# A change to a kernel

A Trainium2 kernel in raw Bass. Each change is traced through the code before it is run; then its result is given, and at the end why.

## The kernel

This version passes the check below. Parts that the changes do not touch are left out, as marked.

~~~python
from contextlib import ExitStack
import numpy as np
import concourse.bass as bass
from concourse import mybir
F32 = mybir.dt.float32
BF16 = mybir.dt.bfloat16
I32 = mybir.dt.int32
I16 = mybir.dt.int16
ALU = mybir.AluOpType
ACT = mybir.ActivationFunctionType
AX = mybir.AxisListType
P = 128
TILES = 5
EDGES = P * TILES
WIN = 32
WIN_BITS = 5
PARTS = 3
PICK = PARTS * WIN
TERMS = 6
SLOTS = 4
AHEAD = SLOTS - 1
PAIR = 2
GB = 7
LB = 2
STRIDE = 12
SLACK = 8
LATE = 16384
EPS = 1e-5
START = SLOTS
NUMBERS = 6
PREP = 12
BEYOND_STEPS = 9
def gnn_kernel(nc, x, src_t, dst_t, dst, eattr_t, w_node, w_node_t, w_e1, b_e1, w_e2, b_e2,
               wa1, ba1, wa2, ba2, bias, ln_g, ln_b, ident, ones, window_row, part_mask, ones_bf, first_node, out):
    N, C = x.shape
    L = w_node.shape[0]
    E = dst.shape[0]
    S = E // EDGES
    ROUNDS = S // SLOTS
    T = E // P
    BLOCKS = -(-N // P)
    GROUPS = BLOCKS // GB
    LGROUPS = BLOCKS // LB
    ROWS = LB * P
    LATEST = latest(S, N)
    LOOPED = len(looped(S, N))
    NPAD = BLOCKS * P
    FULL = N // P
    REST = N - FULL * P
    assert S * EDGES == E and S == ROUNDS * SLOTS + 1 and S % 5 == 0 and GROUPS * GB == BLOCKS
    assert GROUPS % 2 == 0 and BLOCKS % LB == 0 and ROUNDS * SLOTS % STRIDE == 0 and N + LATE < 1 << 15
    assert REST > 0 and WIN == 1 << WIN_BITS
    SP_ROWS = S // 5
    COPIES = S + AHEAD
    AFTER = list(range(LOOPED, LGROUPS))
    TURNS = [LGROUPS - len(AFTER) // 2, len(AFTER) // 2]
    A = eattr_t.shape[0]
    MSG = TILES * 3 * C
    ACC = max(NPAD, 8200 + T)
    HALF = ACC // 2
    ATTR = TERMS * A
    K = PICK + ATTR + PARTS
    BOTTOM = slice(PICK, P)
    SPLIT = 625 if (A * E // P) % 625 == 0 else A * E // P // 15
    SPLITS = A * E // P // SPLIT
    BLANK = BLOCKS // (SPLITS - 1)
    assert SPLITS * SPLIT * P == A * E and SPLITS % 2 == 1 and BLANK * (SPLITS - 1) == BLOCKS and 6 * SPLIT <= SLOTS * MSG and K <= P and PICK % 32 == 0
    ctx = ExitStack()
    with ctx:
        sb = lambda name, shape, dt=F32: ctx.enter_context(nc.sbuf_tensor(name, shape, dt))
        ps = lambda name, shape: ctx.enter_context(nc.psum_tensor(name, shape, F32))
        sem = lambda name: ctx.enter_context(nc.semaphore(name))
        dram = lambda name, shape, dt=F32: nc.dram_tensor(name, shape, dt, kind="Internal").ap()
        table = dram("gather_table", [2 * NPAD, 2 * C])
        ptable = dram("p_table", [L * NPAD, PARTS, C], BF16)
        attr_d = dram("attr_parts", [PARTS, A * E], BF16)
        rel_d = dram("dst_minus_base", [S, EDGES], I16)
        number_d = dram("supertile_numbers", [NUMBERS, S])
        acc = sb("acc", [P, ACC])
        h = sb("h", [P, BLOCKS, C])
        src_all = sb("src_all", [P, T + AHEAD * TILES], I32)
        rel_all = sb("rel_all", [P, T])
        base_i = sb("base_i", [1, S], I32)
        add_base = sb("add_base", [1, S + AHEAD], I32)
        start_i = sb("start_i", [1, S], I32)
# ... lines 86 to 109 left out
        msg = [msg_all[:, k * MSG:(k + 1) * MSG].rearrange("p (j f) -> p j f", j=TILES)
               for k in range(SLOTS)]
        rel_ring = sb("rel_ring", [PICK, SLOTS * EDGES], I16)
        rel = [rel_ring[:, k * EDGES:(k + 1) * EDGES] for k in range(SLOTS)]
        left_ring = sb("left_ring", [P, SLOTS * EDGES], BF16)
        left = [left_ring[:, k * EDGES:(k + 1) * EDGES] for k in range(SLOTS)]
        right = sb("right", [P, SLOTS, 2 * C], BF16)
        ain = msg_all[:, 0:2 * SPLIT].rearrange("p (u n) -> p u n", u=2)
        alow = msg_all[:, 2 * SPLIT:3 * SPLIT]
        apart = msg_all[:, 3 * SPLIT:6 * SPLIT].bitcast(BF16).rearrange("p (u t n) -> p u t n", u=2, t=PARTS)
        z = sb("z", [P, TILES, C])
        zw = sb("zw", [P, TILES, C])
        logit = sb("logit", [P, 2, TILES])
        a = sb("a", [P, 2, TILES])
# ... lines 124 to 173 left out
        s_gat = [sem(f"gathered{k}") for k in range(SLOTS)]
# ... lines 175 to 184 left out
        s_sc = sem("messages_summed")
# ... lines 186 to 203 left out
        s_lw = [sem(f"new_tables_written{u}") for u in range(2)]
        s_xg = [sem(f"x_group_landed{u}") for u in range(2)]
        s_o = sem("output_group_ready")
        s_out = [sem(f"output_written{u}") for u in range(2)]
        s_blank = sem("odd_layers_table_blank")
        s_src = sem("src_landed")
        s_lp = [sem(f"new_p_table_written{u}") for u in range(2)]
        s_cur = sem(
"layer_constants_ready")
        block = ctx.enter_context(nc.Block())
        W_DMAS = 16 * (9 + 3 * L)
        LOADS = 16 * (2 + PARTS)
        PAIR_LOADS = 16 * (1 + PAIR + PARTS)
        IN_DMAS = 4 + SLOTS + 2 + 2 * TERMS + PARTS
        ASTEPS, BSTEPS, TSTEPS = 4, 5, 5
        LSTEPS = 5
        def done(l, s):
            return l * S + s + (START + 1)
        def freed(l, s, ring):
            return l * S + s + (START + 1 - ring)
        def uses(l, i, k):
            return l * (ROUNDS + (k == 0)) + i
        def pair_landed(l, i, k):
            p = k // PAIR
            whole = ROUNDS * PAIR_LOADS + (LOADS if p == 0 else 0)
            alone = isinstance(i, int) and i == ROUNDS
            return l * whole + i * PAIR_LOADS + (LOADS if alone else PAIR_LOADS)
        def mark(eng):
            eng.sem_inc(s_mark, 1)
        def supertiles(eng, stages, nodes=(), between=None):
            last = S - 1 + max((lag for lag, _ in stages), default=0)
            def rounds(i, first):
                for k in range(SLOTS):
                    for lag, body in stages:
                        body(i + (k - lag) // SLOTS, i * SLOTS + (k - lag), (k - lag) % SLOTS)
                    if first is not None:
                        g, r = first
                        for at, body in nodes:
                            if at == r * SLOTS + k:
                                body(g - LATEST, 0, g - LATEST, g * STRIDE - 1)
            for n in [*range(SLOTS)]:
                for lag, body in stages:
                    if n >= lag:
                        body(0, n - lag, n - lag)
            per = STRIDE // SLOTS
            plain = min(LATEST * per, ROUNDS) if nodes else ROUNDS
            with eng.Fori(1, plain) as i:
                rounds(i, None)
            if nodes and LOOPED:
                with eng.Fori(LATEST, LATEST + LOOPED - 1) as g:
                    for r in range(per):
                        rounds(g * per + r, (g, r))
                for r in range(per):
                    rounds((LATEST + LOOPED - 1) * per + r, (LATEST + LOOPED - 1, r))
            for n in range(ROUNDS * SLOTS, last + 1):
                for lag, body in stages:
                    if n - lag < S:
                        body((n - lag) // SLOTS, n - lag, (n - lag) % SLOTS)
            if between is not None:
                between()
            turns = sorted((STRIDE * (e // 2 * 2) + at + e % 2, e, order) for e in range(len(AFTER))
                           for order, (at, _) in enumerate(nodes))
            for _, e, order in turns:
                nodes[order][1](AFTER[e], e % 2, e // 2 + (LOOPED if e % 2 == 0 else 0), S - 1)
        def first_groups(eng, *stages):
            last = GROUPS - 1 + max(lag for lag, _ in stages)
            peel = -(-max(lag for lag, _ in stages) // 2) * 2
# ... lines 271 to 282 left out
        def first_transpose_bank(u):
            return (upd_ps, out_ps)[u]
        def group_done(l, q):
            return l * LGROUPS + q + 2
        def group_freed(l, q, u):
            return l * LGROUPS + q + (1 - u)
        def composite(l):
            return upd_ps[0:C, l // 2, (l % 2) * 2 * C:(l % 2 + 1) * 2 * C]
        def update_bank(u):
            return (upd_ps, out_ps)[u][:, 0, :]
        def transpose_bank(u):
            return (upd_ps, out_ps)[u][0:C, 1, 0:ROWS]
        def acc_group(q):
            return acc[:, bass.ds(q * ROWS, ROWS)]
        def h_group(q):
            return h[:, bass.ds(q * LB, LB), :]
        def beyond_total(eng):
            return eng.value_load(total_i[0:1, 0:1], min_val=0, max_val=S * BLOCKS * (P // WIN))
        def beyond(eng, l, body, total=None, after=None):
            mark(eng)
            if total is None:
                total = beyond_total(eng)
            with eng.If(total > 0):
                with eng.Fori(0, S) as s:
                    more = eng.value_load(more_i[0:1, bass.ds(s, 1)], min_val=0, max_val=BLOCKS * (P // WIN))
                    with eng.If(more > 0):
                        first = eng.value_load(first_i[0:1, bass.ds(s, 1)], min_val=0,
                                               max_val=S * BLOCKS * (P // WIN))
                        with eng.Fori(0, more) as v:
                            body(s, v, l * total + first + v)
                        eng.nop()
                    eng.nop()
                if after is not None:
                    after()
                eng.nop()
            eng.nop()
        rel_row = rel_d.rearrange("(o s) n -> o (s n)", o=1)
        attr_rows = attr_d.rearrange("t (a e) -> (t a) e", a=A)
        def edge_loads(eng, s, k, many, landed):
            width = many * EDGES
            ring = slice(k * EDGES, k * EDGES + width)
            eng.dma_start(rel_ring[:, ring], rel_row[:, bass.ds(s * EDGES, width)].to_broadcast([PICK, width])).then_inc(landed, 16)
            at = PICK
            for parts in range(PARTS, 0, -1):
                eng.dma_start(left_ring[at:at + parts * A, ring],
                              attr_rows[0:parts * A, bass.ds(s * EDGES, width)]).then_inc(landed, 16)
                at += parts * A
        def tab_view():
            return zr_ps[:, :, :].rearrange("p b (u f) -> p (b u) f", u=2)
        def zr_tile(par, j): return zr_ps[:, 2 * par + j // 4, (j % 4) * 2 * C:(j % 4 + 1) * 2 * C]
        def zr_all(par): return zr_ps[:, 2 * par:2 * par + 2, :].rearrange("p b (j f) -> p (b j) f", j=4)
        def z_part(par): return zr_all(par)[:, 0:TILES, 0:C]
        def r_part(par): return zr_all(par)[:, 0:TILES, C:2 * C]
        def dst_flat(): return acc[0:SP_ROWS, 0:5 * EDGES].bitcast(I32)
        def st_rel(): return acc[0:SP_ROWS, 3200:3200 + 5 * EDGES // 2].bitcast(I16)
        def number(r): return acc[0:SP_ROWS, 4800:4800 + NUMBERS * 5].rearrange("p (r n) -> p r n", n=5)[:, r, :]
        def numbers(): return acc[0:SP_ROWS, 4800:4800 + NUMBERS * 5].rearrange("p (r n) -> p r n", n=5)
        def st_base(): return acc[0:SP_ROWS, 4840:4845]
        def st_top(): return acc[0:SP_ROWS, 4845:4850]
        def st_first(): return acc[0:SP_ROWS, 4850:4855]
        def st_next(): return acc[0:SP_ROWS, 4855:4860]
        def off_all(): return acc[:, 5000:5000 + S]
        def number_row(r): return acc[0:1, 5640 + (r - 2) * S:5640 + (r - 1) * S]
        def dst_cols(): return acc[:, 8200:8200 + T].bitcast(I32)
        wa2_c, bias_c, g_c, b_c = (cur[:, n * C:(n + 1) * C] for n in range(4))
        ba2_c, floor_c, row_c = (cur[:, 4 * C + n:4 * C + n + 1] for n in range(3))
        @block.sync
        def _(sp):
            flat_in = eattr_t.rearrange("a e -> (a e)").rearrange("(p n) -> p n", p=P)
            flat_out = attr_d.rearrange("t (p n) -> p t n", p=P)
            sp.dma_start(dst_flat(), dst.rearrange("(p n) -> p n", p=SP_ROWS)).then_inc(s_dst, 16)
            sp.dma_start(st_first(), first_node.rearrange("(p n) -> p n", p=SP_ROWS)).then_inc(s_dst, 16)
            for u in range(2):
                sp.dma_start(ain[:, u, :], flat_in[:, u * SPLIT:(u + 1) * SPLIT]).then_inc(s_ai[u], 16)
# ... lines 357 to 360 left out
            for k in range(SLOTS):
                sp.dma_start(left[k][PICK + ATTR:K, :], ones_bf[0:PARTS, :]).then_inc(s_in, 16)
            sp.dma_start(pidx[:, :], window_row).then_inc(s_in, 16)
            def split_io(c, u, more, piece):
                sp.wait_ge(s_as_, 4 * c + 5)
                mark(sp)
                sp.dma_start(flat_out[:, :, bass.ds(c * SPLIT, SPLIT)], apart[:, u, :, :]).then_inc(s_ao[u], 16)
                if more:
                    sp.dma_start(ain[:, u, :], flat_in[:, bass.ds(c * SPLIT + 2 * SPLIT, SPLIT)]).then_inc(s_ai[u], 16)
                if piece:
                    sp.dma_start(table[bass.ds(NPAD + c * BLANK * P, BLANK * P)].rearrange("(b p) f -> p b f", p=P),
                                 zeros[:, 0:2 * C].unsqueeze(1).to_broadcast([P, BLANK, 2 * C])).then_inc(s_blank, 16)
            split_io(0, 0, True, True)
            sp.dma_start(src_all[:, 0:T], src_t).then_inc(s_src, 16)
            sp.wait_ge(s_base_w, 32)
            sp.dma_start(off_all(), number_d[0].partition_broadcast(P)).then_inc(s_base_r, 16)
            sp.dma_start(start_off[:, :], number_d[1].partition_broadcast(P)).then_inc(s_base_r, 16)
            sp.dma_start(acc[0:1, 5640:5640 + (NUMBERS - 2) * S], number_d[2:NUMBERS].rearrange("r n -> (r n)").unsqueeze(0)).then_inc(s_base_r, 16)
            split_io(1, 1, True, True)
            with sp.Fori(1, SPLITS // 2 - 1) as c2:
                for u in range(2):
# ... lines 382 to 384 left out
            split_io(SPLITS - 1, 0, False, False)
            for u in range(2):
                sp.wait_ge(s_ao[u], 16 * ((SPLITS + 1 - u) // 2) + 16)
            for u in range(2):
                sp.wait_ge(s_tw[u], GROUPS * 16 + 32)
            sp.wait_ge(s_prep, PREP)
            with sp.Fori(0, L) as l:
                for u in range(2):
                    sp.wait_ge(s_lp[u], l * TURNS[u] * 16 + 16)
                sp.wait_ge(s_acc, done(l, -1))
                mark(sp)
                def load_right(k, p_row, landed):
                    sp.dma_start(right[0:PICK, k, 0:C], ptable[bass.ds(p_row, WIN)].rearrange("n t c -> (n t) c")).then_inc(landed, 16)
                def window(s, v, c):
                    node = sp.value_load(start_i[0:1, bass.ds(s, 1)], min_val=0, max_val=N + WIN)
                    sp.wait_ge(s_bs, c * BEYOND_STEPS + 1)
                    row_ = nc.s_assert_within(node + v * WIN + l * NPAD, 0, L * NPAD - WIN)
                    edge_loads(sp, s, 0, 1, s_bd)
                    load_right(0, row_, s_bd)
# ... lines 404 to 406 left out
                round_rows = []
                def step(i, s, k):
                    alone = isinstance(i, int) and i == ROUNDS
                    if k % PAIR:
                        return
                    if k == 0:
                        _, bases = nc.values_load_multi_w_load_instructions(
                            base_i[0:1, bass.ds(s, 1 if alone else SLOTS)], engines=[mybir.EngineType.SP],
                            min_val=0, max_val=N - 1)
                        round_rows[:] = [nc.s_assert_within(base + l * NPAD, 0, L * NPAD - WIN) for base in bases]
                    width = 1 if alone else PAIR
                    sp.wait_ge(s_zr, freed(l, s + width - 1, SLOTS))
                    for n in range(width):
                        load_right(k + n, round_rows[k + n], s_ld[k // PAIR])
                supertiles(sp, [(0, step)])
            for u in range(2):
                sp.wait_ge(s_out[u], 16 + 16 * TURNS[u] + (16 if (len(AFTER) - 1) % 2 == u else 0))
        @block.gpsimd
        def _(pool):
            pool.memset(wraw[:, :, :], 0.0)
            pool.memset(wn[:, :, :], 0.0)
# ... lines 428 to 432 left out
            pool.memset(eps_c[:, :], EPS)
            for l in range(L):
                pool.memset(every[:, l, 4 * C + 1:4 * C + 2], 0.0 if l < L - 1 else -3.0e38)
                pool.memset(every[:, l, 4 * C + 2:4 * C + 3], float(l % 2 * NPAD))
            for l in range(L + 1):
                pool.memset(table_row[:, l:l + 1], float(l % 2 * NPAD))
            pool.iota(iota_w[:, :], pattern=[[1, WIN]], base=0, channel_multiplier=0,
                      allow_small_or_imprecise_dtypes=True).then_inc(s_const, 1)
            for u in range(2):
                pool.sem_inc(s_ao[u], 16)
                pool.sem_inc(s_tw[u], 32)
            pool.sem_inc(s_as_, 1)
            def split(out_parts, whole, low, chain, n):
                pool.tensor_copy(out_parts(0), whole).then_inc(chain, 1)
                pool.wait_ge(chain, n + 1)
                pool.tensor_tensor(low, whole, out_parts(0), ALU.subtract).then_inc(chain, 1)
                pool.wait_ge(chain, n + 2)
                mark(pool)
                pool.tensor_copy(out_parts(1), low).then_inc(chain, 1)
                pool.wait_ge(chain, n + 3)
                pool.tensor_tensor(out_parts(2), low, out_parts(1), ALU.subtract).then_inc(chain, 1)
            def split_chunk(c, i, u):
                pool.wait_ge(s_ai[u], 16 * i + 16)
                pool.wait_ge(s_ao[u], 16 * i + 16)
                pool.wait_ge(s_as_, 4 * c + 1)
                mark(pool)
                split(lambda t: apart[:, u, t, :], ain[:, u, :], alow[:, :], s_as_, 4 * c + 1)
# ... lines 460 to 470 left out
                pool.wait_ge(s_tw[u], GROUPS * 16 + 32)
            total = beyond_total(pool)
            with pool.Fori(0, L) as l:
                for u in range(2):
                    pool.wait_ge(s_lw[u], l * TURNS[u] * 16 + 16)
                mark(pool)
                def gather(k, landed, at=None):
                    at = k if at is None else at
                    for j in range(TILES):
                        pool.indirect_dma_start(
                            out=msg[k][:, j, 0:2 * C], out_offset=None, in_=table,
                            in_offset=bass.IndirectOffsetOnAxis(ap=idx[:, at, j:j + 1], axis=0)).then_inc(landed, 16)
                def window(s, v, c):
                    pool.wait_ge(s_bs, c * BEYOND_STEPS + 2)
                    mark(pool)
                    gather(0, s_bg, SLOTS)
                    pool.wait_ge(s_bg, 16 * TILES)
                    mark(pool)
                    pool.inc_swdge_sem([s_bg], [16 * TILES], mode="sub")
                    pool.sem_inc(s_br, 1)
                def beyond_done():
                    pool.wait_ge(s_bi, l + 1)
                beyond(pool, l, window, total, beyond_done)
                def step(i, s, k):
                    pool.wait_ge(s_idx, l * COPIES + s + 1)
                    pool.wait_ge(s_sc, freed(l, s, SLOTS))
                    mark(pool)
                    gather(k, s_gat[k])
                supertiles(pool, [(0, step)])
        @block.scalar
        def _(act):
            act.dma_start(mask[:, :], part_mask).then_inc(s_in, 16)
            act.dma_start(idn[:, :], ident).then_inc(s_in, 16)
            act.dma_start(hT[C:C + 1, 0, :], ones[0:1, 0:GB * P]).then_inc(s_in, 16)
            act.dma_start(hT[C:C + 1, 1, :], ones[0:1, 0:GB * P]).then_inc(s_in, 16)
            act.wait_ge(s_const, 1)
            for t in range(TERMS):
                rows = slice(PICK + t * A, PICK + (t + 1) * A)
                act.dma_start(wraw[rows, :, 0:C], wa1[:, 2 * C:2 * C + A, :].rearrange("l a c -> a l c")).then_inc(s_in, 16)
                act.dma_start(wraw[rows, :, C:2 * C], w_e1.rearrange("l a c -> a l c")).then_inc(s_in, 16)
            for t in range(PARTS):
# ... lines 512 to 524 left out
            for l in range(L):
                at = (l - 1) % L
                act.dma_start(wn[0:C, at, C:2 * C], w_node[l]).then_inc(s_w, 16)
                act.dma_start(wn[C:C + 1, at, 0:C], ba1[l:l + 1]).then_inc(s_w, 16)
                act.dma_start(wn[C:C + 1, at, C:2 * C], b_e2[l:l + 1]).then_inc(s_w, 16)
            act.wait_ge(s_fl, 10)
            act.dma_start(number_d.rearrange("r (p n) -> p r n", p=SP_ROWS), numbers()).then_inc(s_base_w, 16)
# ... lines 532 to 537 left out
            def first_hT(q, i, u):
                act.wait_ge(s_tr, q + 1)
                act.copy(hT[0:C, u, 0:512], first_transpose_bank(u)[0:C, 0, :])
                act.copy(hT[0:C, u, 512:GB * P], first_transpose_bank(u)[0:C, 1, 0:GB * P - 512]).then_inc(s_ht, 1)
            def first_root(q, i, u):
                act.wait_ge(s_ln0v, q + 1)
                act.activation(st[:, 2, :], st[:, 1, :], ACT.Sqrt, bias=eps_c[:, :], scale=1.0 / C).then_inc(s_ln0r, 1)
            def first_stage(q, i, u):
                act.wait_ge(s_ln0, (q + 1) * LSTEPS + 1)
                act.copy(hs[:, u, :, :], h[:, bass.ds(q * GB, GB), :]).then_inc(s_hs, 1)
            def first_rows(q, i, u):
                act.wait_ge(s_tab, q + 1)
                act.wait_ge(s_tw[u], i * 32 + 32)
                act.copy(tabs[:, u, :, :], tab_view()[:, 0:GB, 0:3 * C]).then_inc(s_tabs, 1)
            def first_store(q, i, u):
                rows = lambda t: t[bass.ds(q * (GB * P), GB * P)].rearrange("(b p) f -> p b f", p=P)
                act.wait_ge(s_pp, q * 4 + 5)
                act.dma_start(rows(table), tabs[:, u, :, 0:2 * C]).then_inc(s_tw[u], 16)
                act.dma_start(rows(ptable.rearrange("n t c -> n (t c)")),
                              pparts[:, u, :, :, :].rearrange("p b t c -> p b (t c)")).then_inc(s_tw[u], 16)
# ... lines 558 to 565 left out
            def index_rows(k, s, row):
                return act.activation(idx[:, k, :], src_all[:, bass.ds(s * TILES, TILES)], ACT.Identity, bias=row)
            def first_indices(l):
                for k in range(AHEAD):
                    index_rows(k, k, table_row[:, bass.ds(l, 1)]).then_inc(s_idx, 1)
            first_indices(0)
            with act.Fori(0, L) as l:
                act.wait_ge(s_acc, done(l, -1))
                act.wait_ge(s_cur, l + 1)
                def window(s, v, c):
                    act.wait_ge(s_bs, c * BEYOND_STEPS + 1)
                    index_rows(SLOTS, s, row_c).then_inc(s_bs, 1)
                    act.wait_ge(s_bs, c * BEYOND_STEPS + 4)
                    act.activation(msg[0][:, :, 2 * C:3 * C], r_part(0), ACT.Relu).then_inc(s_bs, 1)
                    act.wait_ge(s_bs, c * BEYOND_STEPS + 6)
                    act.activation(a[:, 0, :], logit[:, 0, :], ACT.Sigmoid, bias=ba2_c).then_inc(s_bs, 1)
                beyond(act, l, window)
                act.wait_ge(s_bi, l + 1)
                def lay_out(i, s, k):
                    act.wait_ge(s_zsum, freed(l, s, SLOTS))
                    index_rows(k, s, row_c).then_inc(s_idx, 1)
                def next_indices():
                    act.wait_ge(s_zsum, done(l, S - 1))
                    mark(act)
                    first_indices(l + 1)
                def pair_loads(s, k, many):
                    edge_loads(act, s, k, many, s_ld[k // PAIR])
                for k in range(0, SLOTS, PAIR):
                    pair_loads(k, k, PAIR)
                def next_pair(i, s, k):
                    ahead = SLOTS - 1
                    if k % PAIR == PAIR - 1 and not (isinstance(s, int) and s + ahead >= S):
                        many = 1 if isinstance(s, int) and s + ahead == S - 1 else PAIR
                        pair_loads(s + ahead, (k + ahead) % SLOTS, many)
                def take_r(i, s, k):
                    act.wait_ge(s_zr, done(l, s))
                    act.wait_ge(s_sc, freed(l, s, SLOTS))
                    act.activation(msg[k][:, :, 2 * C:3 * C], r_part(k % 2), ACT.Relu).then_inc(s_r, 1)
                def attention(i, s, k):
                    act.wait_ge(s_log, done(l, s))
                    act.wait_ge(s_ahot, freed(l, s, 2))
                    act.activation(a[:, k % 2, :], logit[:, k % 2, :], ACT.Sigmoid, bias=ba2_c).then_inc(s_a, 1)
                def indices(i, s, k):
                    n = k + AHEAD
                    lay_out(i + n // SLOTS, s + AHEAD, n % SLOTS)
                def stage_acc(q, u, v, s):
                    act.wait_ge(s_acc, done(l, s))
                    act.wait_ge(s_up, group_freed(l, q, u))
                    act.copy(accs[:, u, :], acc_group(q)).then_inc(s_as, 1)
                def load_x(q, u, v, s):
                    with act.If(l > L - 2):
                        act.wait_ge(s_o, q + (1 - u))
                        if isinstance(q, int) and q == LGROUPS - 1:
                            act.dma_start(xg[:, u, 0, :], x[FULL * P - P:FULL * P, :]).then_inc(s_xg[u], 16)
                            act.dma_start(xg[0:REST, u, 1, :], x[FULL * P:N, :]).then_inc(s_xg[u], 16)
                        else:
                            act.dma_start(xg[:, u, :, :], x[bass.ds(q * ROWS, ROWS)].rearrange("(b p) c -> p b c", p=P)).then_inc(s_xg[u], 16)
                    act.nop()
                def root(q, u, v, s):
                    act.wait_ge(s_var, l * LGROUPS + q + 1)
                    act.activation(pst[:, u, 2, :], pst[:, u, 1, :], ACT.Sqrt, bias=eps_c[:, :], scale=1.0 / C).then_inc(s_root, 1)
                def stage_h(q, u, v, s):
                    with act.If(l < L - 1):
                        act.wait_ge(s_ub, (l * LGROUPS + q + 1) * BSTEPS + 1)
                        act.wait_ge(s_ltr, group_freed(l, q, u))
                        act.copy(hs[:, u, 0:LB, :], h_group(q)).then_inc(s_lhs, 1)
                    act.nop()
                def take_hT(q, u, v, s):
                    with act.If(l < L - 1):
                        act.wait_ge(s_ltr, group_done(l, q))
                        act.wait_ge(s_ltp, group_freed(l, q, u))
                        act.copy(hT[0:C, u, 0:ROWS], transpose_bank(u)).then_inc(s_lht, 1)
                    act.nop()
# ... lines 639 to 674 left out
            def first_transposes(q, i, u):
                pe.wait_ge(s_hs, q + 1)
                mark(pe)
                for j in range(GB):
                    t = pe.transpose(first_transpose_bank(u)[0:C, j // 4, (j % 4) * P:(j % 4 + 1) * P], hs[:, u, j, :], idn[:, :])
                t.then_inc(s_tr, 1)
            def first_product(q, i, u):
                pe.wait_ge(s_ht, q + 1)
                pe.wait_ge(s_tabs, q + 1)
                for j in range(GB):
                    t = pe.matmul(tab_view()[:, j, 0:3 * C], hT[:, u, j * P:(j + 1) * P], wn[:, L - 1, :],
                                  start=True, stop=True)
                t.then_inc(s_tab, 1)
# ... lines 688 to 693 left out
                def zr_product(par, k):
                    for j in range(TILES):
                        t = pe.matmul(zr_tile(par, j), left[k][0:K, j * P:(j + 1) * P], right[0:K, k, :],
                                      start=True, stop=True)
                    return t
                def message_sum(par, k):
                    for j in range(TILES):
                        t = pe.matmul(out_ps[:, par, 0:WIN], msg[k][:, j, C:3 * C], ahot[:, par, j, :],
                                      start=(j == 0), stop=(j == TILES - 1))
                    return t
                def window(s, v, c):
                    pe.wait_ge(s_bs, c * BEYOND_STEPS + 3)
                    zr_product(0, 0).then_inc(s_bs, 1)
                    pe.wait_ge(s_bs, c * BEYOND_STEPS + 8)
                    message_sum(0, 0).then_inc(s_bs, 1)
                beyond(pe, l, window)
                pe.wait_ge(s_bi, l + 1)
                def products(i, s, k):
                    pe.wait_ge(s_ld[k // PAIR], pair_landed(l, i, k))
                    pe.wait_ge(s_pick, done(l, s))
                    pe.wait_ge(s_zsum, freed(l, s, 2))
                    pe.wait_ge(s_r, freed(l, s, 2))
                    zr_product(k % 2, k).then_inc(s_zr, 1)
                def sums(i, s, k):
                    pe.wait_ge(s_ahot, done(l, s))
                    pe.wait_ge(s_r, done(l, s))
                    pe.wait_ge(s_acc, freed(l, s, 2))
                    message_sum(k % 2, k).then_inc(s_sc, 1)
                def update_product(q, u, v, s):
                    pe.wait_ge(s_as, group_done(l, q))
                    for j in range(LB):
                        t = pe.matmul(update_bank(u)[:, j * C:(j + 1) * C], accs[:, u, j * P:(j + 1) * P],
                                      wo[:, bass.ds(l, 1), :], start=True, stop=True)
                    t.then_inc(s_up, 1)
# ... lines 728 to 743 left out
        def _(dve):
# ... lines 745 to 779 left out
            def squares(raw, sq, mid, stats, width, chain, n):
                dve.tensor_reduce(stats[:, 0, :], raw, axis=AX.X, op=ALU.add).then_inc(chain, 1)
                dve.wait_ge(chain, n + 1)
                dve.scalar_tensor_tensor(mid, stats[:, 0, :].unsqueeze(2).to_broadcast([P, width, C]), -1.0 / C,
                                         raw, ALU.mult, ALU.add).then_inc(chain, 1)
                dve.wait_ge(chain, n + 2)
                dve.tensor_tensor(sq, mid, mid, ALU.mult).then_inc(chain, 1)
                dve.wait_ge(chain, n + 3)
                return dve.tensor_reduce(stats[:, 1, :], sq, axis=AX.X, op=ALU.add)
# ... lines 789 to 803 left out
            def first_centre(q, i, u):
                n = q * LSTEPS + 1
                dve.wait_ge(s_ln0, n)
                squares(h[:, bass.ds(q * GB, GB), :], o1[:, :, :], o2[:, :, :], st, GB, s_ln0, n).then_inc(s_ln0v, 1)
            def first_h(q, i, u):
                n = q * LSTEPS + 1
                dve.wait_ge(s_ln0r, q + 1)
                dve.reciprocal(st[:, 3, :], st[:, 2, :]).then_inc(s_ln0, 1)
                dve.wait_ge(s_ln0, n + 4)
                dve.scalar_tensor_tensor(h[:, bass.ds(q * GB, GB), :], o2[:, :, :], 0.0,
                                         st[:, 3, :].unsqueeze(2).to_broadcast([P, GB, C]),
                                         ALU.max, ALU.mult).then_inc(s_ln0, 1)
            def p_parts(part, whole, low, chain, n):
                dve.wait_ge(chain, n)
                dve.tensor_copy(part(0), whole).then_inc(chain, 1)
                dve.wait_ge(chain, n + 1)
                dve.tensor_tensor(low, whole, part(0), ALU.subtract).then_inc(chain, 1)
                dve.wait_ge(chain, n + 2)
                dve.tensor_copy(part(1), low).then_inc(chain, 1)
                dve.wait_ge(chain, n + 3)
                dve.tensor_tensor(part(2), low, part(1), ALU.subtract).then_inc(chain, 1)
            def first_parts(q, i, u):
                dve.wait_ge(s_tabs, q + 2)
                p_parts(lambda t: pparts[:, u, :, t, :], tabs[:, u, :, 2 * C:3 * C], plow[:, :, :], s_pp, q * 4 + 1)
# ... lines 828 to 854 left out
            with dve.Fori(0, L) as l:
# ... lines 856 to 861 left out
                def window(s, v, c):
                    node = dve.value_load(start_i[0:1, bass.ds(s, 1)], min_val=0, max_val=N + WIN)
                    at = c * BEYOND_STEPS + 1
                    dve.wait_ge(s_bs, at + 1)
                    dve.wait_ge(s_bd, (c + 1) * LOADS)
                    dve.tensor_copy(woff[:, :], start_off[:, bass.ds(s, 1)])
# ... lines 868 to 877 left out
                    dve.tensor_tensor(hot[:, 0, :, :], iota_w[:, :].unsqueeze(1).to_broadcast([P, TILES, WIN]),
                                      drel[:, :].unsqueeze(2).to_broadcast([P, TILES, WIN]), ALU.is_equal).then_inc(s_bs, 1)
                    dve.wait_ge(s_bs, at + 4)
                    dve.wait_ge(s_br, c + 1)
                    dve.tensor_tensor(z[:, :, :], z_part(0), msg[0][:, :, 0:C], ALU.add)
# ... lines 883 to 886 left out
                    dve.tensor_reduce(logit[:, 0, :], zw[:, :, :], axis=AX.X, op=ALU.add).then_inc(s_bs, 1)
                    dve.wait_ge(s_bs, at + 6)
                    dve.tensor_tensor(ahot[:, 0, :, :], hot[:, 0, :, :],
                                      a[:, 0, :].unsqueeze(2).to_broadcast([P, TILES, WIN]), ALU.mult).then_inc(s_bs, 1)
                    dve.wait_ge(s_bs, at + 8)
                    row = nc.s_assert_within(node + v * WIN, 0, N - 1)
                    win = acc[:, bass.ds(row, WIN)]
                    dve.tensor_tensor(win, win, out_ps[:, 0, 0:WIN], ALU.add).then_inc(s_bs, 1)
                beyond(dve, l, window)
                dve.drain().then_inc(s_bi, 1)
                def window_pick(i, s, k):
                    dve.wait_ge(s_ld[k // PAIR], pair_landed(l, i, k))
                    dve.tensor_scalar(left[k][0:PICK, :], rel[k][:, :], pidx[0:PICK, :], None, ALU.is_equal).then_inc(s_pick, 1)
                def z_sum(i, s, k):
                    dve.wait_ge(s_r, done(l, s))
                    dve.wait_ge(s_gat[k], (uses(l, i, k) + 1) * (16 * TILES))
                    dve.tensor_tensor(z[:, :, :], z_part(k % 2), msg[k][:, :, 0:C], ALU.add).then_inc(s_zsum, 1)
                def edge_hot(i, s, k):
                    dve.wait_ge(s_ahot, freed(l, s, 2))
                    dve.tensor_tensor(hot[:, k % 2, :, :], iota_w[:, :].unsqueeze(1).to_broadcast([P, TILES, WIN]),
                                      rel_all[:, bass.ds(s * TILES, TILES)].unsqueeze(2).to_broadcast([P, TILES, WIN]),
                                      ALU.is_equal).then_inc(s_hot, 1)
                def z_weighted(i, s, k):
                    dve.wait_ge(s_zsum, done(l, s))
                    dve.wait_ge(s_log, freed(l, s, 1))
                    dve.scalar_tensor_tensor(zw[:, :, :], z[:, :, :], 0.0,
                                             wa2_c.unsqueeze(1).to_broadcast([P, TILES, C]),
                                             ALU.max, ALU.mult).then_inc(s_zw, 1)
                def logits(i, s, k):
                    dve.wait_ge(s_zw, done(l, s))
                    dve.tensor_reduce(logit[:, k % 2, :], zw[:, :, :], axis=AX.X, op=ALU.add).then_inc(s_log, 1)
                def hot_times_a(i, s, k):
                    dve.wait_ge(s_a, done(l, s))
                    dve.wait_ge(s_hot, done(l, s))
                    dve.tensor_tensor(ahot[:, k % 2, :, :], hot[:, k % 2, :, :],
                                      a[:, k % 2, :].unsqueeze(2).to_broadcast([P, TILES, WIN]), ALU.mult).then_inc(s_ahot, 1)
                round_bases = []
                def add(i, s, k):
                    alone = isinstance(s, int) and s == 0
                    if (k + 3) % SLOTS == 0 or alone:
                        _, bases = nc.values_load_multi_w_load_instructions(
                            add_base[0:1, bass.ds(s + AHEAD, 1 if alone else SLOTS)],
                            engines=[mybir.EngineType.DVE], min_val=0, max_val=N - 1)
                        round_bases[:] = bases
                    base = round_bases[0 if alone else (k + 3) % SLOTS]
                    dve.wait_ge(s_sc, done(l, s))
                    dve.wait_ge(s_acc, freed(l, s, 1))
                    win = acc[:, bass.ds(base, WIN)]
                    dve.tensor_tensor(win, win, out_ps[:, k % 2, 0:WIN], ALU.add).then_inc(s_acc, 1)
                gain = lambda t: t.unsqueeze(1).to_broadcast([P, LB, C])
                def centre(q, u, v, s):
                    dve.wait_ge(s_as, group_done(l, q))
                    dve.tensor_copy(acc_group(q), zeros[:, :]).then_inc(s_clear, 1)
                    dve.wait_ge(s_up, group_done(l, q))
                    dve.wait_ge(s_ub, (l * LGROUPS + q - u) * BSTEPS + 1)
                    n = (l * LGROUPS + q) * ASTEPS + 1
                    dve.wait_ge(s_ua, n)
                    dve.tensor_tensor(p1[:, u, :, :], update_bank(u)[:, 0:LB * C].rearrange("p (b c) -> p b c", c=C),
                                      gain(bias_c), ALU.add).then_inc(s_ua, 1)
                    dve.wait_ge(s_ua, n + 1)
                    squares(p1[:, u, :, :], p1[:, u, :, :], p2[:, u, :, :], pst[:, u, :, :], LB, s_ua, n + 1).then_inc(s_var, 1)
# ... lines 948 to 981 left out
def latest(supertiles, nodes):
    behind = 1
    while any(supertiles * (q + 1) * LB * P / nodes + SLACK > STRIDE * (q + behind)
              for q in looped(supertiles, nodes, behind)):
        behind += 1
    return behind
def looped(supertiles, nodes, behind=None):
    behind = behind or latest(supertiles, nodes)
    strides = (supertiles - 1) // STRIDE
    return range(max(0, min(strides - behind, -(-nodes // (LB * P)) - 1)))
def first_node(supertiles, nodes):
    behind, count = latest(supertiles, nodes), len(looped(supertiles, nodes))
    taken = np.clip(np.arange(supertiles) // STRIDE - behind + 1, 0, count)
    return (taken * LB * P).astype(np.float32)
_WEIGHTS = ["W_node", "W_e1", "b_e1", "W_e2", "b_e2", "Wa1", "ba1", "Wa2", "ba2", "bias", "ln_g", "ln_b"]
def part_mask(attrs):
    part = [j for j in range(PARTS) for _ in range((PARTS - j) * attrs)] + list(range(PARTS))
    m = np.zeros((P, PARTS), np.float32)
    m[np.arange(PICK, PICK + len(part)), part] = 1.0
    return m
def laid_out(inputs):
    keep = np.ascontiguousarray
    src, dst = np.asarray(inputs["src"]), np.asarray(inputs["dst"])
# ... lines 1005 to 1016 left out
        "ident_dram": np.eye(P, dtype=np.float32),
        "ones_dram": np.ones((1, GB * P), np.float32),
        "window_row_dram": (np.arange(P) // PARTS).astype(np.float32).reshape(P, 1),
        "part_mask_dram": part_mask(3),
        "ones_bf_dram": np.ones((PARTS, EDGES), mybir.dt.np(BF16)),
        "first_node_dram": first_node(dst.size // EDGES, inputs["x"].shape[0]),
    }
def kernel(**inputs):
    import concourse.bacc as _bacc
    from concourse.bass_utils import run_bass_kernel_spmd as _run
    arrays = laid_out(inputs)
    nc = _bacc.Bacc("TRN2", target_bir_lowering=False, num_devices=1)
    args = [nc.dram_tensor(k, a.shape, mybir.dt.from_np(a.dtype), kind="ExternalInput").ap() for k, a in arrays.items()]
    out = nc.dram_tensor("out_dram", arrays["x_dram"].shape, F32, kind="ExternalOutput").ap()
    gnn_kernel(nc, *args, out)
    return _run(nc, [arrays], core_ids=[0]).results[0]["out_dram"]
~~~

## The check

Each version is built for the chip and then run in the instruction-level simulator with its race detector on. The run must end, and the outputs must be finite and agree with the reference within bounds. A version can fail by a data race, a semaphore race, a deadlock, NaN or inf, wrong values, a read of memory that it has not written, or a refusal by the build. The simulator fills memory that was never written with NaN and refuses most reads of bytes that still belong to an earlier tile.

## Change 1, to the kernel above

~~~diff
--- before.py
+++ after.py
@@ -4,6 +4,7 @@
 from concourse import mybir
 F32 = mybir.dt.float32
 BF16 = mybir.dt.bfloat16
+U8 = mybir.dt.uint8
 I32 = mybir.dt.int32
 I16 = mybir.dt.int16
 ALU = mybir.AluOpType
@@ -30,13 +31,18 @@
 NUMBERS = 6
 PREP = 12
 BEYOND_STEPS = 9
+LOADED = 8
+STEP_ROWS = 16
+ROW_BYTES = 512
 def gnn_kernel(nc, x, src_t, dst_t, dst, eattr_t, w_node, w_node_t, w_e1, b_e1, w_e2, b_e2,
-               wa1, ba1, wa2, ba2, bias, ln_g, ln_b, ident, ones, window_row, part_mask, ones_bf, first_node, out):
+               wa1, ba1, wa2, ba2, bias, ln_g, ln_b, ident, ones, window_row, part_mask, ones_bf, first_node, src, out):
     N, C = x.shape
     L = w_node.shape[0]
     E = dst.shape[0]
     S = E // EDGES
     ROUNDS = S // SLOTS
+    PERIODS = ROUNDS * SLOTS // STRIDE
+    TURN = STRIDE // SLOTS
     T = E // P
     BLOCKS = -(-N // P)
     GROUPS = BLOCKS // GB
@@ -49,6 +55,7 @@
     REST = N - FULL * P
     assert S * EDGES == E and S == ROUNDS * SLOTS + 1 and S % 5 == 0 and GROUPS * GB == BLOCKS
     assert GROUPS % 2 == 0 and BLOCKS % LB == 0 and ROUNDS * SLOTS % STRIDE == 0 and N + LATE < 1 << 15
+    assert PERIODS == LATEST + LOOPED and LATEST > 1 and STEP_ROWS % LOADED == 0 and P // STEP_ROWS < STRIDE - 1 and ROW_BYTES == 8 * C
     assert REST > 0 and WIN == 1 << WIN_BITS
     SP_ROWS = S // 5
     COPIES = S + AHEAD
@@ -76,6 +83,7 @@
         attr_d = dram("attr_parts", [PARTS, A * E], BF16)
         rel_d = dram("dst_minus_base", [S, EDGES], I16)
         number_d = dram("supertile_numbers", [NUMBERS, S])
+        row_d = dram("single_row_offsets", [2, PERIODS + 1, P], I32)
         acc = sb("acc", [P, ACC])
         h = sb("h", [P, BLOCKS, C])
         src_all = sb("src_all", [P, T + AHEAD * TILES], I32)
@@ -114,6 +122,11 @@
         left_ring = sb("left_ring", [P, SLOTS * EDGES], BF16)
         left = [left_ring[:, k * EDGES:(k + 1) * EDGES] for k in range(SLOTS)]
         right = sb("right", [P, SLOTS, 2 * C], BF16)
+        staged = sb("staged", [P, 2 * C])
+        row_at = sb("row_at", [1, P], I32)
+        row_src = sb("row_src", [PERIODS + 1, P], I32)
+        row_off = sb("row_off", [PERIODS + 1, 2, P], I32)
+        half_byte = sb("half_byte", [P, 2])
         ain = msg_all[:, 0:2 * SPLIT].rearrange("p (u n) -> p u n", u=2)
         alow = msg_all[:, 2 * SPLIT:3 * SPLIT]
         apart = msg_all[:, 3 * SPLIT:6 * SPLIT].bitcast(BF16).rearrange("p (u t n) -> p u t n", u=2, t=PARTS)
@@ -208,6 +221,12 @@
         s_blank = sem("odd_layers_table_blank")
         s_src = sem("src_landed")
         s_lp = [sem(f"new_p_table_written{u}") for u in range(2)]
+        s_rsrc = sem("single_row_sources_landed")
+        s_roff = sem("single_row_offsets_made")
+        s_rofd = sem("single_row_offsets_written")
+        s_at = sem("single_row_offsets_landed")
+        s_one = sem("single_rows_landed")
+        s_tile = sem("single_row_tile_landed")
         s_cur = sem(
 "layer_constants_ready")
         block = ctx.enter_context(nc.Block())
@@ -230,34 +249,42 @@
             return l * whole + i * PAIR_LOADS + (LOADS if alone else PAIR_LOADS)
         def mark(eng):
             eng.sem_inc(s_mark, 1)
+        turn = []
+        def fetched(l, g, r):
+            own = STRIDE // SLOTS * 16 * TILES - 16
+            return l * (PERIODS * own) + g * own + (r + 1) * (16 * TILES) - (16 if r == TURN - 1 else 0)
         def supertiles(eng, stages, nodes=(), between=None):
             last = S - 1 + max((lag for lag, _ in stages), default=0)
-            def rounds(i, first):
+            def rounds(g, r, first):
+                i = g * TURN + r
                 for k in range(SLOTS):
                     for lag, body in stages:
+                        back = (k - lag) // SLOTS
+                        turn[:] = (g, r + back) if r + back >= 0 else (g - 1, r + back + TURN)
                         body(i + (k - lag) // SLOTS, i * SLOTS + (k - lag), (k - lag) % SLOTS)
-                    if first is not None:
-                        g, r = first
+                    if first:
                         for at, body in nodes:
                             if at == r * SLOTS + k:
                                 body(g - LATEST, 0, g - LATEST, g * STRIDE - 1)
             for n in [*range(SLOTS)]:
                 for lag, body in stages:
                     if n >= lag:
+                        turn[:] = (0, 0)
                         body(0, n - lag, n - lag)
-            per = STRIDE // SLOTS
-            plain = min(LATEST * per, ROUNDS) if nodes else ROUNDS
-            with eng.Fori(1, plain) as i:
-                rounds(i, None)
-            if nodes and LOOPED:
-                with eng.Fori(LATEST, LATEST + LOOPED - 1) as g:
-                    for r in range(per):
-                        rounds(g * per + r, (g, r))
-                for r in range(per):
-                    rounds((LATEST + LOOPED - 1) * per + r, (LATEST + LOOPED - 1, r))
+            for r in range(1, TURN):
+                rounds(0, r, False)
+            with eng.Fori(1, LATEST) as g:
+                for r in range(TURN):
+                    rounds(g, r, False)
+            with eng.Fori(LATEST, LATEST + LOOPED - 1) as g:
+                for r in range(TURN):
+                    rounds(g, r, True)
+            for r in range(TURN):
+                rounds(LATEST + LOOPED - 1, r, True)
             for n in range(ROUNDS * SLOTS, last + 1):
                 for lag, body in stages:
                     if n - lag < S:
+                        turn[:] = divmod((n - lag) // SLOTS, TURN)
                         body((n - lag) // SLOTS, n - lag, (n - lag) % SLOTS)
             if between is not None:
                 between()
@@ -372,6 +399,9 @@
                                  zeros[:, 0:2 * C].unsqueeze(1).to_broadcast([P, BLANK, 2 * C])).then_inc(s_blank, 16)
             split_io(0, 0, True, True)
             sp.dma_start(src_all[:, 0:T], src_t).then_inc(s_src, 16)
+            handed = src[0:PERIODS * STRIDE * EDGES].rearrange("(g m n) -> g m n", g=PERIODS, n=EDGES)[:, STRIDE - 1, EDGES - P:EDGES]
+            sp.dma_start(row_src[0:PERIODS, :], handed).then_inc(s_rsrc, 16)
+            sp.dma_start(row_src[PERIODS:PERIODS + 1, :], handed[0:1, :]).then_inc(s_rsrc, 16)
             sp.wait_ge(s_base_w, 32)
             sp.dma_start(off_all(), number_d[0].partition_broadcast(P)).then_inc(s_base_r, 16)
             sp.dma_start(start_off[:, :], number_d[1].partition_broadcast(P)).then_inc(s_base_r, 16)
@@ -388,9 +418,14 @@
             for u in range(2):
                 sp.wait_ge(s_tw[u], GROUPS * 16 + 32)
             sp.wait_ge(s_prep, PREP)
+            sp.wait_ge(s_rofd, 16)
+            mark(sp)
+            bytes_ = table.rearrange("n f -> (n f)").bitcast(U8).unsqueeze(0)
+            sp.sem_inc(s_tile, 16)
             with sp.Fori(0, L) as l:
                 for u in range(2):
                     sp.wait_ge(s_lp[u], l * TURNS[u] * 16 + 16)
+                    sp.wait_ge(s_lw[u], l * TURNS[u] * 16 + 16)
                 sp.wait_ge(s_acc, done(l, -1))
                 mark(sp)
                 def load_right(k, p_row, landed):
@@ -418,7 +453,38 @@
                     sp.wait_ge(s_zr, freed(l, s + width - 1, SLOTS))
                     for n in range(width):
                         load_right(k + n, round_rows[k + n], s_ld[k // PAIR])
-                supertiles(sp, [(0, step)])
+                def offsets(g):
+                    sp.dma_start(row_at[:, :], row_d[bass.ds(l & 1, 1), bass.ds(g, 1), :].rearrange("o g p -> (o g) p")).then_inc(s_at, 16)
+                def single_rows(g, n):
+                    if n == 0:
+                        sp.wait_ge(s_at, (l * (PERIODS + 1) + g) * 16 + 16)
+                        sp.wait_ge(s_tile, (l * PERIODS + g) * 16 + 16)
+                        mark(sp)
+                    for at in range(n * STEP_ROWS, (n + 1) * STEP_ROWS, LOADED):
+                        _, offs = nc.values_load_multi_w_load_instructions(
+                            row_at[0:1, at:at + LOADED], engines=[mybir.EngineType.SP], min_val=0,
+                            max_val=(2 * NPAD - 1) * ROW_BYTES,
+                            skip_runtime_bounds_check_because="the sources are nodes, as in the indices of the gathers")
+                        for j, off in enumerate(offs):
+                            sp.dma_start(staged[at + j:at + j + 1, :].bitcast(U8),
+                                         bytes_[:, bass.ds(off, ROW_BYTES)]).then_inc(s_one, 16)
+                def hand_over(g, s):
+                    sp.wait_ge(s_one, (l * PERIODS + g + 1) * (16 * P))
+                    sp.wait_ge(s_sc, freed(l, s, SLOTS))
+                    mark(sp)
+                    sp.dma_start(msg[SLOTS - 1][:, TILES - 1, 0:2 * C], staged[:, :]).then_inc(s_tile, 16)
+                offsets(0)
+                with sp.Fori(0, PERIODS) as g:
+                    for n in range(STRIDE):
+                        step(g * TURN + n // SLOTS, g * STRIDE + n, n % SLOTS)
+                        if n < P // STEP_ROWS:
+                            single_rows(g, n)
+                        if n == P // STEP_ROWS:
+                            offsets(g + 1)
+                    hand_over(g, g * STRIDE + STRIDE - 1)
+                step(ROUNDS, S - 1, 0)
+                sp.wait_ge(s_at, (l + 1) * ((PERIODS + 1) * 16))
+                mark(sp)
             for u in range(2):
                 sp.wait_ge(s_out[u], 16 + 16 * TURNS[u] + (16 if (len(AFTER) - 1) % 2 == u else 0))
         @block.gpsimd
@@ -436,6 +502,8 @@
                 pool.memset(every[:, l, 4 * C + 2:4 * C + 3], float(l % 2 * NPAD))
             for l in range(L + 1):
                 pool.memset(table_row[:, l:l + 1], float(l % 2 * NPAD))
+            for half in range(2):
+                pool.memset(half_byte[:, half:half + 1], float(half * NPAD * ROW_BYTES))
             pool.iota(iota_w[:, :], pattern=[[1, WIN]], base=0, channel_multiplier=0,
                       allow_small_or_imprecise_dtypes=True).then_inc(s_const, 1)
             for u in range(2):
@@ -474,9 +542,9 @@
                 for u in range(2):
                     pool.wait_ge(s_lw[u], l * TURNS[u] * 16 + 16)
                 mark(pool)
-                def gather(k, landed, at=None):
+                def gather(k, landed, at=None, tiles=TILES):
                     at = k if at is None else at
-                    for j in range(TILES):
+                    for j in range(tiles):
                         pool.indirect_dma_start(
                             out=msg[k][:, j, 0:2 * C], out_offset=None, in_=table,
                             in_offset=bass.IndirectOffsetOnAxis(ap=idx[:, at, j:j + 1], axis=0)).then_inc(landed, 16)
@@ -491,12 +559,15 @@
                 def beyond_done():
                     pool.wait_ge(s_bi, l + 1)
                 beyond(pool, l, window, total, beyond_done)
-                def step(i, s, k):
+                def step(s, k, tiles):
                     pool.wait_ge(s_idx, l * COPIES + s + 1)
                     pool.wait_ge(s_sc, freed(l, s, SLOTS))
                     mark(pool)
-                    gather(k, s_gat[k])
-                supertiles(pool, [(0, step)])
+                    gather(k, s_gat[k], tiles=tiles)
+                with pool.Fori(0, PERIODS) as g:
+                    for n in range(STRIDE):
+                        step(g * STRIDE + n, n % SLOTS, TILES - 1 if n == STRIDE - 1 else TILES)
+                step(S - 1, 0, TILES)
         @block.scalar
         def _(act):
             act.dma_start(mask[:, :], part_mask).then_inc(s_in, 16)
@@ -569,6 +640,12 @@
                 for k in range(AHEAD):
                     index_rows(k, k, table_row[:, bass.ds(l, 1)]).then_inc(s_idx, 1)
             first_indices(0)
+            act.wait_ge(s_rsrc, 32)
+            for half in range(2):
+                act.activation(row_off[:, half, :], row_src[:, :], ACT.Identity, bias=half_byte[0:PERIODS + 1, half:half + 1],
+                               scale=float(ROW_BYTES)).then_inc(s_roff, 1)
+            act.wait_ge(s_roff, 2)
+            act.dma_start(row_d.rearrange("h g p -> g h p"), row_off[:, :, :]).then_inc(s_rofd, 16)
             with act.Fori(0, L) as l:
                 act.wait_ge(s_acc, done(l, -1))
                 act.wait_ge(s_cur, l + 1)
@@ -899,7 +976,13 @@
                     dve.tensor_scalar(left[k][0:PICK, :], rel[k][:, :], pidx[0:PICK, :], None, ALU.is_equal).then_inc(s_pick, 1)
                 def z_sum(i, s, k):
                     dve.wait_ge(s_r, done(l, s))
-                    dve.wait_ge(s_gat[k], (uses(l, i, k) + 1) * (16 * TILES))
+                    if k == SLOTS - 1:
+                        g, r = turn
+                        dve.wait_ge(s_gat[k], fetched(l, g, r))
+                        if r == TURN - 1:
+                            dve.wait_ge(s_tile, (l * PERIODS + g) * 16 + 32)
+                    else:
+                        dve.wait_ge(s_gat[k], (uses(l, i, k) + 1) * (16 * TILES))
                     dve.tensor_tensor(z[:, :, :], z_part(k % 2), msg[k][:, :, 0:C], ALU.add).then_inc(s_zsum, 1)
                 def edge_hot(i, s, k):
                     dve.wait_ge(s_ahot, freed(l, s, 2))
@@ -1020,6 +1103,7 @@
         "part_mask_dram": part_mask(3),
         "ones_bf_dram": np.ones((PARTS, EDGES), mybir.dt.np(BF16)),
         "first_node_dram": first_node(dst.size // EDGES, inputs["x"].shape[0]),
+        "src_dram": keep(src),
     }
 def kernel(**inputs):
     import concourse.bacc as _bacc
~~~

### Trace

**Step 1. The hunks in order.**
- Constants: `U8`, `LOADED`=8, `STEP_ROWS`=16, `ROW_BYTES`=512, the argument `src`, `PERIODS`, `TURN`=3, and an assert.
- Memory: DRAM `row_d`; SBUF `staged`, `row_at`, `row_src`, `row_off`, `half_byte`.
- Semaphores: `s_rsrc`, `s_roff`, `s_rofd`, `s_at`, `s_one`, `s_tile`.
- `supertiles`: loops run over periods of 12 supertiles, and `turn` records (period, round). `fetched` is new.
- SP: loads `row_src`, waits on `s_rofd` and `s_lw`, and gets its own loop with `offsets`, `single_rows`, `hand_over`.
- Pool: memsets `half_byte`, and gathers 4 tiles instead of 5 at n=11.
- ACT: makes `row_off` and writes `row_d`.
- DVE: `z_sum` waits for `fetched` when k=3, and also for `s_tile` when r == TURN - 1.
- Host: `src_dram`.

**Step 2. Sizes and the assert.** S must be 12m+1 and a multiple of 5. The printed offsets (`5640 + 4*S` up to 8200, `SPLIT` 625) fit S=625, E=400000, ROUNDS=156, PERIODS=52. With N near 12500, BLOCKS=98 and LGROUPS=49. `latest`: 12.8(q+1)+8 against 12(q+b) needs 0.8q+20.8 <= 12b, so b=5 and LOOPED=min(47,48)=47. The sum is 52=PERIODS. Also 8 < 11 and 512=8*64, so the assert holds. The shapes themselves are inferred. Growth is about 2.5 KiB per partition; the total cannot be formed from the printed lines.

**Step 3. Does the reshaped `supertiles` visit the same work?** The prologue is n=0..3. Then `rounds(0, 1)` and `rounds(0, 2)` cover i=1,2; g=1..4 covers i=3..14; g=5..50 and the peeled g=51 cover i=15..155. Previously the plain loop was 1..14, with the same remainder, and nodes still run from g=LATEST.

New Python integers appear in i=1,2. Does an `isinstance` test misfire? `alone` in `add` needs s==0. Loads are made at k=1, and s=0 must already come from the prologue or `round_bases` would be empty, so no integer zero appears later. `next_pair` compares s+3 with 624 or 625, while s is below 12. `pair_landed` compares i with 156. All give the old result.

**Step 4. `turn` and `fetched`.** Slot 3 serves n=3, 7, 11, receiving 5, 5 and 4 gathers: 80, 160, 224. `own`=240-16=224. `fetched(0,0,r)` gives 80, 160, 224; `fetched(0,1,0)` is 304; g=51,r=2 gives 51*224+224=11648, and the next layer starts at 52*224=11648, plus 80. For a stage with lag beyond k, `back`=-1; at r=0 this gives (g-1, 2), which is right. In the epilogue s=623 gives divmod(155,3)=(51,2). r is always a Python integer, so `if r == TURN - 1` is decided at trace time.

**Step 5. Are the single rows the omitted rows?** Pool omits j=4 at supertile 12g+11. `handed` takes m=11 and columns 512:640, which is tile 4 there, partition p in order. The product uses `left[k][0:K, j*P:(j+1)*P]`, so partition p of tile j is edge s*640+j*128+p. The layout and dtype of `src` and `src_t` are in the partly omitted `laid_out`; no printed line contradicts this.

**Step 6. Offsets.** ACT waits `s_rsrc` 32, the full count of both loads, including the 53rd row. `half_byte` is set by Pool before the `iota` that increments `s_const`, and each Pool core does its own share in order. ACT computes src*512 + half*NPAD*512, at most 12,844,544, below 2^24. The Trainium skill says ScalarE computes in fp32 internally, so these integers are exact. ACT waits `s_roff` 2 before the store of `row_off`, and SP waits `s_rofd` 16 before reading `row_d`. `l & 1` chooses the half matching `row_c`, l%2*NPAD. The greatest offset plus 512 is exactly the table's byte size.

**Step 7. `row_at`.** `offsets(0)` takes `s_at` to 16 in layer 0, and period 0 waits for 16. At n=8, after all 16 sets of register loads, SP issues `offsets(1)`; period 1 waits 32. Period 51 issues `offsets(52)`, inside the 53 rows. The layer ends waiting (l+1)*848, and the next layer's `offsets(0)` is awaited at 848+16. One transfer is in flight at a time, and the register loads precede the overwrite on SP.

**Step 8. `staged` and shared counts.** The Trainium skill warns that transfers sharing a semaphore can satisfy a partial wait. Here 128 transfers share `s_one`, but the sole wait is for the full total, 2048 in period 0, 4096 in period 1, 106496 at the end of layer 0. No later row is issued until that wait and the next `s_tile` wait pass. `s_tile` begins at 16; period 0 waits 16, `hand_over` makes 32, DVE waits 32, period 1 waits 32. The copy out of `staged` is thus complete before reuse. Whether a semaphore value above 65535 is limited, the Trainium skill does not say; this remains a risk.

**Step 9. Target of `hand_over`.** It writes `msg[3][:, 4, 0:2C]` after `s_sc` reaches done(l, s-4). PE's sum for s-4 waited on `s_ahot`, which follows DVE's chain from `z_sum`, so both old readers are finished, and the old gather was awaited. Pool writes only tiles 0..3 for s. Its next full gather, s+4, waits done(l,s), which needs `z_sum(s)` and therefore `s_tile`. ACT writes columns 2C:3C, disjoint. The setup overlay is retired by SP's full `s_ao` waits. Beyond windows use `msg[0]`.

**Step 10. Can SP's blocking wait close a cycle?** At s=11, SP waits for sums of 7. Right halves through 11 were issued at n=10. PE's sum of 7 needs products of 7 plus the lag, well covered; ACT loads the left side itself. Pool never waits on SP within this loop. `s_lw` at the layer start is the same threshold Pool uses. No cycle appears.

**Step 11. Table hazards.** In layer l, SP reads half l%2 after all `s_lw` stores of that half. Those bytes are rewritten only in layer l+1, after its sums, which follow the last `z_sum` of layer l and its `s_tile`, hence the full `s_one`. The omitted `store` body prevents checking its own waits, but its data depend on those sums.

**Step 12. Operands.** The row copies are uint8 to uint8 from SP, 512 bytes each, with no cast. The `row_off` DMA matches at [53,2,128]. ACT's bias spans the same 53 partitions. These are legal; builder support for `l & 1` in a slice is not shown.

**Step 13. Forecast.** No fault was followed to a failure. The riskiest new access is the `hand_over` write into `msg[3]`, closed by `sp.wait_ge(s_sc, freed(l, s, SLOTS))` before it and DVE's `s_tile` wait after it. Remaining doubts are the large `s_one` value, the unseen space total and builder acceptance. A pass is expected.

Verdict before the run: it passes the check (chance of passing: 77 in 100).

### Result

The version passed the check. It also gave the right result on a Trainium2 chip.

## Why change 1 passed

A near version failed with a semaphore race:

~~~text
SemaphoreRace: The program ends on core 0 but no engine of the core is ordered after these semaphore increments. Wait for each on core 0 before the program ends (a plain Pool drain also waits for Pool's own DMAs):
  semaphore $180 single_row_offsets_landed: SP (I-976) (incremented it to 2544)
~~~

From that version to this one:

~~~diff
--- before.py
+++ after.py
@@ -460,4 +460,5 @@
                         sp.wait_ge(s_at, (l * (PERIODS + 1) + g) * 16 + 16)
                         sp.wait_ge(s_tile, (l * PERIODS + g) * 16 + 16)
+                        mark(sp)
                     for at in range(n * STEP_ROWS, (n + 1) * STEP_ROWS, LOADED):
                         _, offs = nc.values_load_multi_w_load_instructions(
@@ -483,4 +484,6 @@
                     hand_over(g, g * STRIDE + STRIDE - 1)
                 step(ROUNDS, S - 1, 0)
+                sp.wait_ge(s_at, (l + 1) * ((PERIODS + 1) * 16))
+                mark(sp)
             for u in range(2):
                 sp.wait_ge(s_out[u], 16 + 16 * TURNS[u] + (16 if (len(AFTER) - 1) % 2 == u else 0))
~~~

The place that could most easily break is the end of `row_at`'s transfer chain. In each layer `offsets(0)` and then `offsets(g + 1)` at n=8 issue 53 loads, because `PERIODS` is 52 (worked out, not printed). `single_rows` waits for `(l * (PERIODS + 1) + g) * 16 + 16`, at most 52 of them, so `offsets(52)` has no wait inside its own layer. The next layer's first wait, one load higher, covers it. The last layer has no successor.

The message says `incremented it to 2544`: 2544 = 3 * 53 * 16, which implies three layers. That is the final `offsets(52)`. The rule comes from the message: some engine must be ordered after each of these increments, here that of a DMA, before the program ends. The added `sp.wait_ge(s_at, (l + 1) * ((PERIODS + 1) * 16))` reaches 3 * 848 = 2544 and meets it. The `mark(sp)` in the other hunk is not named by the message and does not wait for this load.

The data side holds too. `hand_over` waits for the full `s_one` total and for `s_sc`, and `z_sum` waits for `s_tile` before it reads tile 4 of `msg[3]`.

The trace in hindsight. The forecast was right. Steps 8 and 9 decided it. Step 7 recounts the wait as 848 per layer, but uses it only for overwrite order and misses the end-of-program rule.

Step 6, "The greatest offset plus 512 is exactly the table's byte size", is false: `REST > 0` makes N less than NPAD, so real sources stop short; only the `max_val` bound plus 512 equals it.

Step 10, "Pool never waits on SP within this loop", is false: Pool waits on `s_sc`, whose sums need `z_sum`, which needs SP's `s_tile`. No cycle followed.

Steps 2 and 5 used inferred shapes and the unseen `laid_out`, step 10 unprinted lags, step 11 the unseen `store`. The result settles the space, the builder's acceptance and the `s_one` counts, up to 319488.

To carry over. When a prefetch issues one load more than its loop consumes, check that something waits for the last load's full count, in the final layer too, where no later trip's wait covers it.
